# A change to a kernel

A Trainium2 kernel in raw Bass. Each change is traced through the code before it is run; then its result is given, and at the end why.

## The inputs

From the reference program:

~~~python
kernel_name = 'mk_gnn_resnorm_d4_gnn_r8_b9cd20'
~~~

The reference program's inputs, by name, type and shape:

~~~text
x: float32 [6250, 96]
src: int32 [106250]
dst: int32 [106250]
edge_attr_4: float32 [106250, 4]
edge_weight: float32 [106250]
L0_gnn_W1: float32 [96, 96]
L0_gnn_b1: float32 [96]
L0_gnn_W2: float32 [96, 96]
L0_gnn_b2: float32 [96]
L1_gnn_Wl1: float32 [96, 96]
L1_gnn_bl1: float32 [96]
L1_gnn_Wr1: float32 [96, 96]
L1_gnn_Wl2: float32 [96, 96]
L1_gnn_bl2: float32 [96]
L1_gnn_Wr2: float32 [96, 96]
L2_gnn_mlp_w: float32 [96, 192]
L2_gnn_mlp_b: float32 [96]
L3_gnn_W_node: float32 [96, 96]
L3_gnn_b_node: float32 [96]
L3_gnn_g_node: float32 [96]
L3_gnn_beta_node: float32 [96]
L3_gnn_W_edge: float32 [4, 96]
L3_gnn_b_edge: float32 [96]
L3_gnn_g_edge: float32 [96]
L3_gnn_beta_edge: float32 [96]
L3_gnn_W_msg: float32 [288, 96]
L3_gnn_b_msg: float32 [96]
L3_gnn_g_msg: float32 [96]
L3_gnn_beta_msg: float32 [96]
~~~

## The kernel

This version passes the check below. Parts that the changes do not touch are left out, as marked.

~~~python
import concourse.bass as bass
from concourse import mybir
from contextlib import ExitStack
def build(nc, x, pairs, weight_rows, edges, tails, mats_dram, rows_dram, bias_rows, cols, w_edge, out, N, E, F, FE):
    mats = list(mats_dram)
    fp32, bf16, fp16, i32 = mybir.dt.float32, mybir.dt.bfloat16, mybir.dt.float16, mybir.dt.int32
    ALU, ACT, AX = mybir.AluOpType, mybir.ActivationFunctionType, mybir.AxisListType
    P, U = 128, 8
    GE = P * U
    NG = -(-E // GE)
    NG += -NG % 4
    NT = NG * U
    FT, RT = E // P, E % P
    NPAD_E = NG * GE - E
    NB = -(-N // P)
    CB = 7
    assert NB % CB == 0 and F % 32 == 0 and F < P and RT
    NCH = NB // CB
    CW = CB * P
    NP = NB * P
    AW = NP + P
    MAXK = -(-N // P) + 1
    WIN, WIN_MUL, WIN_SHIFT = 80, 205, 14
# ... lines 24 to 28 left out
    WN, VW = 5, 25
    NV, NVT = 10, N // (10 * WN)
    BW = VW * WN
# ... lines 32 to 35 left out
    NBLK, GFIRST = 39, 80
    NODE0 = NBLK * BW
    NGATH = NG - GFIRST
    NTILE = NBLK * VW
    GT = GFIRST * U
    assert NODE0 <= N and NGATH > 0
    WBLK, WFIRST = 20, 40
# ... lines 43 to 47 left out
    with ctx:
        def sb(name, shape, dt=fp32):
            return ctx.enter_context(nc.sbuf_tensor(name, shape, dt))
        def pb(name, shape, dt=fp32):
            return ctx.enter_context(nc.psum_tensor(name, shape, dt))
        def sem(name):
            return ctx.enter_context(nc.semaphore(name))
        table = nc.dram_tensor("table", (NP, F), fp32, kind="Internal").ap()
        qtable = nc.dram_tensor("qtable", (AW, 3 * F), bf16, kind="Internal").ap()
        degrow = nc.dram_tensor("degrow", (NB, P), fp32, kind="Internal").ap()
# ... lines 58 to 66 left out
        X = sb("X", [P, NB, F])
        TAB = sb("TAB", [P, NB, F])
        aggX = sb("aggX", [F + 1, AW])
        aggT = aggX[0:F, :]
        spare = sb("spare", [P, NP])
        rT = spare[0:F, :]
# ... lines 73 to 80 left out
        ident = sb("ident", [P, P])
# ... lines 82 to 86 left out
        eps_col = sb("eps_col", [P, 1])
# ... lines 88 to 108 left out
        est = sb("est", [F, 2])
        msq = sb("msq", [F, 1])
# ... lines 111 to 115 left out
        work = [work_all[:, i * CB * P:(i + 1) * CB * P] for i in range(4)]
        ARENA = 82272 // 4
# ... lines 118 to 128 left out
        first = Carve(0, 4 * ARENA)
# ... lines 130 to 151 left out
        second = Carve(0, 4 * ARENA)
# ... lines 153 to 191 left out
        R = [tail[:, t_at:t_at + F], R1]
# ... lines 193 to 198 left out
        ps45 = pb("ps45", [P, 8, P])
        ps67 = pb("ps67", [P, 8, P])
        ps6 = ps67[:, 0:4, :].rearrange("p b n -> p (b n)")
        ps7 = ps67[:, 4:8, :].rearrange("p b n -> p (b n)")
        psA = [ps01, ps23]
        def mat(name):
            return M[0:F, mats.index(name), :]
        def bias(name):
            return brow[0:1, bias_rows.index(name), :]
        def cvec(name):
            return col[:, cols.index(name):cols.index(name) + 1]
        def flat(ap):
            return ap.rearrange("p a b -> p (a b)")
        class Chain:
            def __init__(self, eng, semaphore, base, length):
                self.eng, self.sem, self.base, self.length, self.n = eng, semaphore, base, length, 0
            def __call__(self, ins):
                self.n += 1
                ins.then_inc(self.sem, 1)
                self.eng.wait_ge(self.sem, self.base + self.n)
            def done(self):
                assert self.n == self.length, (self.n, self.length)
# ... lines 221 to 227 stand in the diff
        ea_h = [ea6[:, :, h * KE:(h + 1) * KE].rearrange("p g (c u f) -> p g c (u f)", c=PARTS, f=FE) for h in range(2)]
        NW = NV * NVT
# ... lines 230 to 268 left out
        step = {}
        with nc.Block() as block:
            @block.vector
            def _(eng):
# ... lines 273 to 323 left out
                f_out = f_far[:, 0:NT - GT]
# ... lines 325 to 401 left out
            def _(eng):
# ... lines 403 to 413 left out
                eng.affine_select(out=ident[:, :], in_=ident[:, :], compare_op=ALU.not_equal, fill=1.0,
                                  base=0, pattern=[[-1, P]], channel_multiplier=1).then_inc(s_const, 1)
# ... lines 416 to 423 left out
                for sel, lo, hi in ((0, 0, 3 * CU), (1, 3 * CU, 5 * CU), (2, 5 * CU, 6 * CU)):
                    eng.affine_select(out=rowsel[:, sel:sel + 1], in_=rowsel[:, sel:sel + 1], compare_op=ALU.is_ge, fill=0.0,
                                      base=-lo, pattern=[[0, 1]], channel_multiplier=1).then_inc(s_sel, 1)
# ... lines 427 to 554 left out
        centre, squared, sd_up = sem("centre"), sem("squared"), sem("sd_up")
# ... lines 556 to 613 left out
        with nc.Block() as block:
# ... lines 615 to 634 left out
                def load(m):
                    g = m % NBLK
                    eng.wait_ge(applied, block_end(m - 3))
                    eng.dma_start(flat(blk[m % 3]), blocks_dram[g:g + 1, :, :].rearrange("a p c -> (a p) c")).then_inc(blk_in[m % 3], 16)
# ... lines 639 to 920 left out
                def first(r, c):
                    k = (r - 1) * NCH + c
                    b, t = slice(c * CB, (c + 1) * CB), tt3[c % 2]
                    base = {1: 0, 2: 3, 3: 1, 4: 3}
                    link = Chain(eng, e_link, sum(NCH * base[i] for i in range(1, r)) + c * base[r], base[r])
                    eng.wait_ge(prod, k + 1)
                    got_ps = psA[c % 2][:, 0:CB, 0:F]
                    if r in (2, 4) and c > 1:
                        eng.wait_ge(rows_up, r * NCH + c - 1)
                    if r == 1:
                        nc.vector.scalar_tensor_tensor(out=TAB[:, b, :], in0=got_ps, scalar=0.0, in1=bc(dinv2[:, b]),
                                                       op0=ALU.max, op1=ALU.mult).then_inc(rows_up, 1)
                        eng.wait_ge(rows_up, NCH + c + 1)
                        eng.sem_inc(prod_read, 1)
                    elif r == 2:
                        nc.vector.scalar_tensor_tensor(out=t, in0=got_ps, scalar=0.0, in1=bc(dinv[:, b]), op0=ALU.max, op1=ALU.mult).then_inc(prod_read, 1)
                        eng.wait_ge(prod_read, k + 1)
                        link(nc.vector.tensor_tensor(t, t, X[:, b, :], ALU.add))
                    else:
                        nc.vector.tensor_tensor(t, got_ps, bc(rdeg[:, b]), ALU.mult).then_inc(prod_read, 1)
                        eng.wait_ge(prod_read, k + 1)
                        link(nc.vector.tensor_tensor(t, t, RB[:, b, :], ALU.add))
                    if r == 3:
                        nc.vector.tensor_scalar(TAB[:, b, :], t, 0.0, None, ALU.max).then_inc(rows_up, 1)
                    elif r != 1:
                        link(nc.vector.tensor_reduce(s1[c % 2], t, AX.X, ALU.add))
                        link(nc.vector.tensor_scalar(s1[c % 2], s1[c % 2], -1.0 / F, None, ALU.mult))
                        eng.sem_inc(centre, 1)
                    link.done()
                    if r in (2, 3):
                        nc.vector.memset(aggT[:, c * CW:(c + 1) * CW], 0.0).then_inc(zeroed, 1)
# ... lines 952 to 1047 left out
            def _(eng):
# ... lines 1049 to 1057 left out
                def count(c):
# ... lines 1059 to 1117 left out
                def product(r, c):
                    k = (r - 1) * NCH + c
                    if c >= 2:
                        eng.wait_ge(prod_read, k - 1)
                    elif r > 1:
                        eng.wait_ge(prod_read, (r - 1) * NCH)
                    if r == 1 and c == 0:
                        eng.wait_ge(deg_sd, 2)
                    for j in range(CB):
                        b = c * CB + j
                        out_ps = psA[c % 2][:, j, 0:F]
                        if r < 3:
                            last = nc.tensor.matmul(out_ps, aggX[:, b * P:(b + 1) * P], M[:, mats.index(LAYER[r]), :], start=True, stop=True)
                        else:
                            last = nc.tensor.matmul(out_ps, aggT[:, b * P:(b + 1) * P], mat(LAYER[r]), start=True, stop=True)
                    last.then_inc(prod, 1)
# ... lines 1134 to 1145 left out
                for r in range(1, ROUNDS):
                    for p in range(NU):
# ... lines 1148 to 1151 left out
                        if is_block:
                            m = (r - 1) * NBLK + i
                            if r == 1:
                                eng.wait_ge(evac, EV * (i + 1))
                                tiles = list(range((i + 2) * VW, (i + 3) * VW)) if i + 2 < NBLK else []
                            else:
                                eng.wait_ge(blk_in[m % 3], 16 * (m // 3 - (NBLK - m % 3 + 2) // 3 + 1))
                                tiles = []
# ... lines 1160 to 1204 left out
        k_link = sem("k_link")
# ... lines 1206 to 1211 left out
        wapplied = sem("wapplied")
        BUILT0, EVAC0, HOT0 = NTILE, NBLK * EV, (ROUNDS - 1) * NGATH
# ... lines 1214 to 1220 stand in the diff
        ws_rel, ws_w, ok_col = small[:, 40:41], small[:, 48:49], small[:, 56:57]
        sum_ps = ps6[0:F, 0:P]
        ea_ps2 = ps7[0:KE, 0:P].bitcast(bf16).rearrange("p (h e) -> p h e", h=2)
        er_banks = ps45
# ... lines 1225 to 1228 left out
        STEPS = PT + NB
# ... lines 1230 to 1239 left out
        def ln_first(link, tt3, s1):
            link(nc.vector.tensor_reduce(s1, tt3, AX.X, ALU.add))
            link(nc.vector.tensor_scalar(s1, s1, -1.0 / F, None, ALU.mult))
        def stddev(eng, tt3, s1, v1, root):
            eng.wait_ge(nd_var, root + 1)
            for j in range(CB):
                last = nc.scalar.activation(sq3[:, j, :], tt3[:, j, :], ACT.Square, bias=s1[:, j:j + 1], accum_out=v1[:, j:j + 1])
            last.then_inc(nd_sq, 1)
            eng.wait_ge(nd_sq, root + 1)
            eng.sem_inc(loop_gate, 1)
            nc.scalar.activation(v1, v1, ACT.Sqrt, bias=eps_col[:, 0:1], scale=1.0 / F).then_inc(nd_sd, 1)
# ... lines 1251 to 1257 left out
        with nc.Block() as block:
            @block.gpsimd
            def _(eng):
                S = strays(eng)
                with eng.Fori(0, S) as i:
                    n = i + S * (ROUNDS - 1)
                    eng.wait_ge(l_sum, n + S)
                    nc.gpsimd.tensor_copy(l_idx_sb[:, :], flat(idx_all[:, :, :])[:, bass.ds(i % NT, 1)]).then_inc(l_idx, 1)
                    eng.wait_ge(l_idx, n + 1)
                    eng.sem_inc(loop_gate, 1)
                    eng.indirect_dma_start(
                        out=wrows[NROW - 1][:, 0, :], out_offset=None, in_=table[:, :],
                        in_offset=bass.IndirectOffsetOnAxis(ap=l_idx_sb[:, 0:1], axis=0)).then_inc(ws_rows, 16)
                for k in range(NWG):
# ... lines 1272 to 1275 left out
                    eng.sem_inc(loop_gate, 1)
                    for u in range(U):
                        eng.indirect_dma_start(
# ... lines 1279 to 1285 stand in the diff
                    eng.wait_ge(eaT_ps, EPC * (i - 1))
                    eng.dma_start(ea_ring[i % 2].rearrange("p g c -> p (g c)"), ea6_dram[:, i * EPC * 2 * KE:(i + 1) * EPC * 2 * KE]).then_inc(ea_in[i % 2], 16)
                eng.wait_ge(wapplied, PAIRS)
                eng.dma_start(ea6.rearrange("p g c -> p (g c)"), ea6_dram[:, :]).then_inc(s_rest, 16)
                for c in range(NCH):
                    eng.wait_ge(p_p, c + 1)
                    eng.dma_start(table[c * CW:(c + 1) * CW, :].rearrange("(b p) f -> p b f", p=P), TAB[:, c * CB:(c + 1) * CB, :]).then_inc(p_tab, 16)
                eng.wait_ge(p_tab, 16 * NCH)
            @block.scalar
            def _(eng):
                def new_rows(c):
                    eng.wait_ge(p_T, c + 1)
                    if c >= 2:
                        eng.wait_ge(p_pmm, c - 1)
                    nc.scalar.activation(newT[c % 2][0:F, :], flat(ps45[0:F, 0:CB, :]), ACT.Copy).then_inc(p_xT, 1)
                def source_operands(c):
                    eng.wait_ge(p_pmm, c + 1)
                    nc.scalar.activation(TAB[:, c * CB:(c + 1) * CB, :], ps67[:, 0:CB, 0:F], ACT.Copy).then_inc(p_p, 1)
# ... lines 1304 to 1319 left out
                def edge_sums(e):
# ... lines 1321 to 1325 left out
                    nc.scalar.activation(er_out[0:F, :], flat(er_banks[0:F, :, :]), ACT.Relu,
                                         bias=cvec("b_edge"), accum_out=erst[e % 2][:, 0:1]).then_inc(er_relu, 1)
# ... lines 1328 to 1349 left out
            def _(eng):
# ... lines 1351 to 1388 left out
                def stray_sums():
                    eng.sem_inc(loop_gate, 1)
                    with eng.Fori(0, S) as i:
# ... lines 1392 to 1397 left out
                        at = eng.value_load(basek_i[0:1, bass.ds(t // U, 1)], min_val=0, max_val=NP)
# ... lines 1399 to 1406 left out
                def into_nodes(k, dense):
                    at = eng.value_load(group_base[0:1, WFIRST + k:WFIRST + k + 1], min_val=0, max_val=NP)
# ... lines 1409 to 1450 left out
                def first(c):
                    link = Chain(eng, nd_link, max(4 * c - 1, 0), 3)
                    t = ttr[c % 2]
                    eng.wait_ge(nd_sum, c + 1)
                    if c > 1:
                        eng.wait_ge(nd_out, c - 1)
                    link(nc.vector.tensor_tensor(t, psA[c % 2][:, 0:CB, 0:F], RB[:, c * CB:(c + 1) * CB, :], ALU.add))
                    eng.sem_inc(nd_read, 1)
                    ln_first(link, t, s1r[c % 2])
                    eng.sem_inc(nd_var, 1)
                    link.done()
                def second(c):
                    link = Chain(eng, nd_link, min(4 * c + 6, 4 * NCH - 1), 1)
                    ln_second(eng, link, lambda j: X[:, c * CB + j, :], ttr[c % 2], s1r[c % 2], v1r[c % 2], c).then_inc(nd_out, 1)
# ... lines 1465 to 1472 left out
            def _(eng):
# ... lines 1474 to 1569 left out
                def turn_result(c):
                    eng.wait_ge(nd_out, c + 1)
                    if c:
                        eng.wait_ge(p_xT, c)
                    for j in range(CB):
                        last = nc.tensor.transpose(ps45[0:F, j, :], X[:, c * CB + j, :], ident[:, :])
                    last.then_inc(p_T, 1)
                def source_product(c):
                    eng.wait_ge(p_xT, c + 1)
                    if c:
                        eng.wait_ge(p_p, c)
                    for j in range(CB):
                        last = nc.tensor.matmul(ps67[:, j, 0:F], newT[c % 2][0:F, j * P:(j + 1) * P], mat("Wsrc"), start=True, stop=True)
                    last.then_inc(p_pmm, 1)
# ... lines 1584 to 1587 left out
                for c in range(NCH):
                    turn_result(c)
# ... lines 1590 to 1620 stand in the diff
            if engine == "vector":
                link = Chain(eng, bn_link, 0, EDGE_LINKS)
                link(nc.vector.tensor_scalar(bcol(6), cvec("b_edge"), 0.0, None, ALU.max))
                link(nc.vector.tensor_tensor(bcol(7), bcol(6), bcol(6), ALU.mult))
                link(nc.vector.scalar_tensor_tensor(out=est[:, 0:1], in0=bcol(6), scalar=-float(NPAD_E), in1=est[:, 0:1],
# ... lines 1626 to 1632 stand in the diff
                link.done()
        EDGE_LINKS = BN_LINKS + 6
        qparts = [t[:, :].bitcast(bf16)[:, 0:CB * 3 * F].rearrange("p (b t f) -> p b t f", t=3, f=F) for t in (big, big3)]
        qst3 = [t[:, :].bitcast(bf16)[:, 0:CB * 3 * F].rearrange("p (b c) -> p b c", c=3 * F) for t in (big, big3)]
        qf = TAB[:, 0:CB, :]
        qpad = flat(oh[0]).bitcast(bf16)[:, 0:3 * F]
        nodesT = [work[2], work[3]]
        p_mm, p_q, p_r = sem("p_mm"), sem("p_q"), sem("p_r")
# ... lines 1641 to 1644 left out
        assert NWG % NROW == 0
        MSG0 = NG + 24
        names = "oh ohb eaT eaTs ohT ohTs er ers pre hs relu sq msq".split()
        q = {name: sem(f"q_{name}") for name in names}
        q_win = [sem("q_win0"), sem("q_win1")]
        q_pass, f_stat, f_deg = sem("q_pass"), sem("f_stat"), sem("f_deg")
        tabf = TAB[:, :, :].rearrange("p b f -> p (b f)")
        UF = U * F
        h32, hsum = [tabf[:, r * UF:(r + 1) * UF] for r in range(2)], big3[:, 0:UF]
        sqbuf = [work[1 + r][:, 0:UF].rearrange("p (u f) -> p u f", f=F) for r in range(2)]
        UW = U * WIN
        oh32 = [o.rearrange("p (u n) -> p u n", n=WIN) for o in (
            flat(oh[0])[:, 0:UW], flat(oh[1])[:, 0:UW], *(tabf[:, 2 * UF + i * UW:2 * UF + (i + 1) * UW] for i in range(2)))]
        ohb = [tabf[:, 2 * UF + 2 * UW:2 * UF + 3 * UW].bitcast(bf16)[:, r * UW:(r + 1) * UW].rearrange("p (u n) -> p u n", n=WIN) for r in range(2)]
# ... lines 1659 to 1664 stand in the diff
                K = passes(eng)
                with eng.Fori(0, K) as k:
                    for g in range(NG):
                        eng.wait_ge(q["hs"], k * NG + max(g - 1, 2))
                        eng.sem_inc(loop_gate, 1)
                        for u in range(U):
                            eng.indirect_dma_start(
                                out=rows[g % NROW][:, u, :], out_offset=None, in_=table[:, :],
                                in_offset=bass.IndirectOffsetOnAxis(ap=idx_all[:, g, u:u + 1], axis=0)).then_inc(gathered[g % NROW], 16)
            @block.sync
            def _(eng):
                K = passes(eng)
                eng.wait_ge(p_split, 1)
                for r in range(2):
                    eng.dma_start(qtable[NP + r * (P // 2):NP + (r + 1) * (P // 2), :], qpad[r * (P // 2):(r + 1) * (P // 2), :]).then_inc(m_q[r], 16)
                for c in range(NCH):
                    eng.wait_ge(p_split, c + 2)
# ... lines 1682 to 1688 stand in the diff
                    eng.sem_inc(loop_gate, 1)
                    for g in range(NG):
                        at = eng.value_load(basek_i[0:1, g:g + 1], min_val=0, max_val=NP)
                        eng.wait_ge(q["pre"], k * NG + g + 1)
                        eng.dma_start(qwin[g % 2][0:WIN, :], qtable[bass.ds(at, WIN), :]).then_inc(q_win[g % 2], 16)
            @block.scalar
            def _(eng):
                K = passes(eng)
                edge_constants("scalar", eng)
                def node_rows(c):
                    eng.wait_ge(p_T, NCH + c + 1)
                    if c >= 2:
                        eng.wait_ge(p_mm, c - 1)
# ... lines 1702 to 1721 stand in the diff
                    def wait(name, g):
                        eng.wait_ge(q[name], k * NG + g + 3)
                    def operands(g, r):
                        wait("eaT", g)
                        nc.scalar.activation(eaT[r][:, :, :], ea_ps, ACT.Copy).then_inc(q["eaTs"], 1)
                    def features(g, r):
                        wait("er", g)
                        wait("pre", g - 1)
                        nc.scalar.activation(big[0:F, :], flat(ps01[0:F, :, :]), ACT.Relu, bias=cvec("b_edge")).then_inc(q["ers"], 1)
                    def messages(g, r):
                        wait("hs", g)
                        eng.wait_ge(summed, k * NG + MSG0 + g + 3)
                        nc.scalar.activation(h32[r], hsum, ACT.Relu).then_inc(q["relu"], 1)
                        wait("relu", g)
                        nc.scalar.activation(flat(sqbuf[r]), h32[r], ACT.Square).then_inc(q["sq"], 1)
                    def narrow_hots(g, s):
                        wait("oh", g)
                        wait("ohT", g - 2)
                        nc.scalar.activation(flat(ohb[s % 2]), flat(oh32[s]), ACT.Copy).then_inc(q["ohb"], 1)
                    for g in range(2):
# ... lines 1742 to 1759 stand in the diff
                nc.vector.tensor_copy(bias_bc[:, :], ps45[:, 0, 0:F]).then_inc(p_q, 1)
                eng.wait_ge(p_q, 1)
                def target_operands(c):
                    hi, mid, lo = (qparts[c % 2][:, :, part, :] for part in range(3))
                    link = Chain(eng, p_link, c * 4, 4)
                    eng.wait_ge(p_qmm, c + 1)
                    link(nc.vector.tensor_tensor(qf, ps45[:, 0:CB, 0:F], bias_bc[:, :].unsqueeze(1).to_broadcast([P, CB, F]), ALU.add))
                    eng.sem_inc(p_q, 1)
# ... lines 1768 to 1771 left out
                    link.done()
                    nc.vector.tensor_tensor(lo, qf, mid, ALU.subtract).then_inc(p_split, 1)
# ... lines 1774 to 1794 stand in the diff
                    vlink(nc.vector.tensor_scalar(work[0][:, 0:NG * U], flat(dstrel[:, :, :]), iotak[:, 0:1], float(WIN), ALU.subtract, ALU.is_lt))
                    vlink(nc.vector.tensor_tensor(flat(w_all[:, :, :]), flat(w_all[:, :, :]), work[0][:, 0:NG * U], ALU.mult))
                    vlink.done()
                    eng.sem_inc(q_pass, 1)
# ... lines 1799 to 1816 left out
                    def accumulate_sums(g, r):
                        add = accumulate(eng, aggT, g, (ps6, ps7)[r][0:F, 0:WIN])
                        eng.wait_ge(summed, k * NG + MSG0 + g + 5)
                        eng.wait_ge(acc_done, k * NG + MSG0 + g + 2)
# ... lines 1821 to 1845 stand in the diff
                K = passes(eng)
                eng.sem_inc(summed, MSG0 - NWG + 4)
                edge_constants("tensor", eng)
                def turn_nodes(c):
                    if c >= 2:
                        eng.wait_ge(p_xT, NCH + c - 1)
                    for j in range(CB):
                        last = nc.tensor.transpose(psA[c % 2][0:F, j, :], X[:, c * CB + j, :], ident[:, :])
                    last.then_inc(p_T, 1)
                def products(c):
                    eng.wait_ge(p_xT, NCH + c + 1)
                    eng.wait_ge(p_q, c + 1)
                    for j in range(CB):
                        last = nc.tensor.matmul(ps45[:, j, 0:F], nodesT[c % 2][0:F, j * P:(j + 1) * P], mat("Wdst"), start=True, stop=True)
                    last.then_inc(p_qmm, 1)
                    if c:
                        eng.wait_ge(p_r, c)
# ... lines 1863 to 1875 left out
                with eng.Fori(0, K) as k:
# ... lines 1877 to 1893 left out
                    def preact(g, r, half):
# ... lines 1895 to 1898 left out
                        for u in range(U):
                            nc.tensor.matmul(ps23[:, u, 0:F], big[0:F, u * P:(u + 1) * P], mat("Wfeat"), start=True, stop=False)
                            for part in range(3):
# ... lines 1902 to 1916 stand in the diff
                        last.then_inc(summed, 1)
                    def step(g):
                        if g + 1 < NG:
                            preact(g + 1, (g + 1) % 2, (g + 1) // 2)
                        if g + 2 < NG:
                            operands(g + 2, (g + 2) % 4)
                        sums(g, g % 4)
                    operands(0, 0)
                    preact(0, 0, 0)
# ... lines 1926 to 2024 stand in the diff
                eng.wait_ge(f_dma, 16 * (NCH + 1))
MATS = ["L0W1", "L0W2", "L1Wl1T", "L1Wr1T", "L1Wl2T", "L1Wr2T", "L2WaT", "L2WbT", "Wnode", "Wsrc", "Wdst", "Wfeat"]
ROWS = ["L0b1", "L0b2", "L1bl1", "L1bl2", "L2b", "b_msg"]
COLS = ["b_edge", "g_edge", "beta_edge", "b_node", "g_node", "beta_node", "g_msg", "beta_msg"]
def kernel(**inputs):
# ... lines 2030 to 2033 left out
    N, F = a["x"].shape
    E, FE = a["edge_attr_4"].shape
# ... lines 2036 to 2042 left out
    for part in ("edge", "node", "msg"):
# ... lines 2044 to 2047 left out
    def given(name, array):
        array = np.ascontiguousarray(array)
        arrays[f"in_{name}"] = array
        return nc.dram_tensor(f"in_{name}", array.shape, mybir.dt.from_np(array.dtype), kind="ExternalInput").ap()
    x = given("x", a["x"])
    P = 128
# ... lines 2054 to 2067 left out
~~~

## The check

Each version is built for the chip and then run in the instruction-level simulator with its race detector on. The run must end, and the outputs must be finite and agree with the reference within bounds. A version can fail by a data race, a semaphore race, a deadlock, NaN or inf, wrong values, a read of memory that it has not written, or a refusal by the build. The simulator fills memory that was never written with NaN and refuses most reads of bytes that still belong to an earlier tile. The race detector takes semaphore waits and drains, with what follows from them, as order. Queue order serves between TensorE's matmuls and transposes, except in the row-tile case below; on another engine it does not order a compute instruction's write after an earlier compute instruction's read, whatever the distance. It also counts as data races, when nothing orders them, two engines on one PSUM bank and 32-partition quadrant, reads included; two matmuls from different row tiles of one tiling mode into one bank and quadrant; and two Pool instructions in which different Q7 cores both read or both write the same 16 partitions, the cores being counted from each operand's start partition. A wait on an engine's compute instruction covers its earlier compute instructions. Most reads of SBUF or PSUM bytes last written under another tensor's name are refused, padding included.

## Change 1, to the kernel above

~~~diff
--- before.py
+++ after.py
@@ -221,7 +221,7 @@
         loop_gate = sem("loop_gate")
         s_pad, s_dst, s_src, s_ea, s_w, s_const = sem("s_pad"), sem("s_dst"), sem("s_src"), sem("s_ea"), sem("s_w"), sem("s_const")
         s_sel, s_mask, s_pe, s_dve = sem("s_sel"), sem("s_mask"), sem("s_pe"), sem("s_dve")
-        s_act, s_less, s_split, s_ea6, s_bias = sem("s_act"), sem("s_less"), sem("s_split"), sem("s_ea6"), sem("s_bias")
+        s_act, s_less, s_ea6, s_bias = sem("s_act"), sem("s_less"), sem("s_ea6"), sem("s_bias")
         tabf = TAB[:, :, :].rearrange("p b f -> p (b f)")
         dst_i = tabf[:, 0:NT].bitcast(i32)
         ea_rest = tabf[:, NT:NT * (FE + 1)].rearrange("p (g c) -> p g c", c=U * FE)
@@ -1214,7 +1214,7 @@
         ws_rows = sem("ws_rows")
         xT = work[2]
         newT = [work[0], work[2]]
-        p_T, p_xT, p_pmm, p_p, p_tab, p_ones = sem("p_T"), sem("p_xT"), sem("p_pmm"), sem("p_p"), sem("p_tab"), sem("p_ones")
+        p_T, p_xT, p_pmm, p_p, p_tab = sem("p_T"), sem("p_xT"), sem("p_pmm"), sem("p_p"), sem("p_tab")
         sq3 = big3[:, 0:CB * F].rearrange("p (b f) -> p b f", f=F)
         ttr = [work[1][:, 0:CB * F].rearrange("p (b f) -> p b f", f=F), work[3][:, 0:CB * F].rearrange("p (b f) -> p b f", f=F)]
         s1r, v1r = [small[:, 0:CB], small[:, 8:8 + CB]], [small[:, 16:16 + CB], small[:, 24:24 + CB]]
@@ -1279,7 +1279,7 @@
                             out=wrows[k % NROW][:, u, :], out_offset=None, in_=table[:, :],
                             in_offset=bass.IndirectOffsetOnAxis(ap=idx_all[:, WFIRST + k, u:u + 1], axis=0)).then_inc(gathered[k % NROW], 16)
                 eng.wait_ge(nd_read, NCH)
-                nc.gpsimd.memset(spare[F:F + 2, :], 1.0).then_inc(p_ones, 1)
+                nc.gpsimd.memset(spare[F:F + 1, :], 1.0)
             @block.sync
             def _(eng):
                 for i in range(2, NG // EPC):
@@ -1590,31 +1590,31 @@
                     if c + 2 < NCH:
                         result_product(c + 2)
                     source_product(c)
-        bn = sb("bn", [F, 24])
+        bn = sb("bn", [F, 40])
         bn_sd, bn_pe, bn_link = sem("bn_sd"), sem("bn_pe"), sem("bn_link")
         BN_LINKS = 9
         def bcol(i):
             return bn[:, i:i + 1]
-        def batchnorm(eng, link, total, square, count, gamma, beta, at, n):
+        def batchnorm(eng, link, total, square, count, gamma, beta, at, var_up, sd_up, n):
             mean, var, tmp, scale, shift = bcol(at + 2), bcol(at + 3), bcol(at + 4), bcol(at), bcol(at + 1)
             link(nc.vector.tensor_scalar(mean, total, 1.0 / count, None, ALU.mult))
             link(nc.vector.tensor_scalar(var, square, 1.0 / count, None, ALU.mult))
             link(nc.vector.tensor_tensor(tmp, mean, mean, ALU.mult))
             link(nc.vector.tensor_tensor(var, var, tmp, ALU.subtract))
             link(nc.vector.tensor_scalar(var, var, 0.0, None, ALU.max))
-            eng.sem_inc(bn_var, 1)
-            eng.wait_ge(bn_sd, n + 1)
+            eng.sem_inc(var_up, 1)
+            eng.wait_ge(sd_up, n + 1)
             link(nc.vector.reciprocal(var, var))
             link(nc.vector.tensor_tensor(scale, var, cvec(gamma), ALU.mult))
             link(nc.vector.tensor_tensor(tmp, mean, scale, ALU.mult))
             link(nc.vector.tensor_tensor(shift, cvec(beta), tmp, ALU.subtract))
-        def batch_stddev(eng, at, n):
-            eng.wait_ge(bn_var, n + 1)
-            nc.scalar.activation(bcol(at + 3), bcol(at + 3), ACT.Sqrt, bias=eps_col[0:F, 0:1]).then_inc(bn_sd, 1)
+        def batch_stddev(eng, at, var_up, sd_up, n):
+            eng.wait_ge(var_up, n + 1)
+            nc.scalar.activation(bcol(at + 3), bcol(at + 3), ACT.Sqrt, bias=eps_col[0:F, 0:1]).then_inc(sd_up, 1)
         bn_var = sem("bn_var")
         def edge_constants(engine, eng):
             if engine == "scalar":
-                batch_stddev(eng, 0, 0)
+                batch_stddev(eng, 0, bn_var, bn_sd, 0)
             if engine == "tensor":
                 eng.wait_ge(bn_link, BN_LINKS + 4)
                 nc.tensor.matmul(ps23[0:1, 0, 0:F], bcol(1), mat("Wfeat"), start=True, stop=True).then_inc(bn_pe, 1)
@@ -1626,7 +1626,7 @@
                                                     op0=ALU.mult, op1=ALU.add))
                 link(nc.vector.scalar_tensor_tensor(out=est[:, 1:2], in0=bcol(7), scalar=-float(NPAD_E), in1=est[:, 1:2],
                                                     op0=ALU.mult, op1=ALU.add))
-                batchnorm(eng, link, est[:, 0:1], est[:, 1:2], E, "g_edge", "beta_edge", 0, 0)
+                batchnorm(eng, link, est[:, 0:1], est[:, 1:2], E, "g_edge", "beta_edge", 0, bn_var, bn_sd, 0)
                 eng.wait_ge(bn_pe, 1)
                 link(nc.vector.tensor_tensor(crow[0:1, :], ps23[0:1, 0, 0:F], bias("b_msg"), ALU.add))
                 link(nc.vector.tensor_scalar(mat("Wfeat"), mat("Wfeat"), bcol(0), None, ALU.mult))
@@ -1659,6 +1659,17 @@
         ohT_sb = big2[0:WIN, :].bitcast(bf16)[:, 0:GE].rearrange("p (u e) -> p u e", e=P)
         ohT_ps = ps45[0:WIN, 0:4, :].rearrange("p b n -> p (b n)").bitcast(bf16).rearrange("p (u e) -> p u e", e=P)
         ea_ps = ps45[0:KE, 4, :].bitcast(bf16).rearrange("p (h e) -> p h e", h=2)
+        NODE_SQ, NODE_BN, NODE_MM, NODE_TILES = 4, 12, 14, 3
+        NADD = -(-NB // NODE_TILES)
+        NODE_AT = {NODE_MM + 2 * i: i for i in range(NADD)}
+        assert NODE_SQ + NCH < NODE_BN and max(NODE_AT) + 1 < NG
+        nb_var, nb_sd, nb_link, nf_add = sem("nb_var"), sem("nb_sd"), sem("nb_link"), sem("nf_add")
+        NB_LINKS = BN_LINKS + 5
+        sq_scratch = tabf[0:F, 2 * UF + 3 * UW:2 * UF + 3 * UW + CW]
+        assert 2 * UF + 3 * UW + CW <= NB * F
+        node_cols, nodes_scale = work[3][0:F, 2 * F:3 * F + 1], work[3][0:F + 1, F:2 * F]
+        node_ps = [t[:, P + 1:P + 1 + NODE_TILES * F].rearrange("p (b f) -> p b f", f=F) for t in (ps6, ps7)]
+        first_pass = bcol(38)
         with nc.Block() as block:
             @block.gpsimd
             def _(eng):
@@ -1682,7 +1693,7 @@
                     eng.dma_start(qtable[c * CW:(c + 1) * CW, :].rearrange("(b p) f -> p b f", p=P), qst3[c % 2]).then_inc(m_q[c % 2], 16)
                 for r in range(2):
                     eng.wait_ge(m_q[r], Q_STORED[r])
-                eng.dma_start(spare[F:F + 1, 0:NP], degrow.rearrange("(a b) p -> a (b p)", a=1)).then_inc(f_deg, 16)
+                eng.dma_start(aggX[F:F + 1, 0:NP], degrow.rearrange("(a b) p -> a (b p)", a=1)).then_inc(f_deg, 16)
                 eng.wait_ge(f_deg, 16)
                 with eng.Fori(0, K) as k:
                     eng.wait_ge(q_pass, k + 1)
@@ -1702,20 +1713,19 @@
                     nc.scalar.activation(nodesT[c % 2][0:F, :], flat(psA[c % 2][0:F, 0:CB, :]), ACT.Copy).then_inc(p_xT, 1)
                 def node_features(c):
                     eng.wait_ge(p_mm, c + 1)
-                    nc.scalar.activation(rT[:, c * CW:c * CW + 4 * P], ps6[0:F, :], ACT.Relu, bias=cvec("b_node"))
-                    nc.scalar.activation(rT[:, c * CW + 4 * P:(c + 1) * CW], ps7[0:F, 0:CW - 4 * P], ACT.Relu,
-                                         bias=cvec("b_node")).then_inc(p_r, 1)
+                    w = min(CW, N - c * CW) - 4 * P
+                    if w < CW - 4 * P:
+                        nc.scalar.activation(rT[:, c * CW + 4 * P + w:(c + 1) * CW], ps7[0:F, w:CW - 4 * P], ACT.Relu, bias=cvec("b_node"))
+                    nc.scalar.activation(rT[:, c * CW:c * CW + 4 * P], ps6[0:F, :], ACT.Relu, bias=cvec("b_node"),
+                                         accum_out=bcol(24 + 2 * c))
+                    nc.scalar.activation(rT[:, c * CW + 4 * P:c * CW + 4 * P + w], ps7[0:F, 0:w], ACT.Relu, bias=cvec("b_node"),
+                                         accum_out=bcol(25 + 2 * c)).then_inc(p_r, 1)
                 for c in range(NCH):
                     node_rows(c)
                     if c:
                         node_features(c - 1)
                 node_features(NCH - 1)
                 eng.wait_ge(p_r, NCH)
-                for c in range(NCH):
-                    w = min(CW, N - c * CW)
-                    nc.scalar.activation(work[1][0:F, 0:w], rT[:, c * CW:c * CW + w], ACT.Square, accum_out=bn[:, 16 + c:17 + c]).then_inc(f_stat, 1)
-                    eng.wait_ge(f_stat, c + 1)
-                batch_stddev(eng, 8, 1)
                 eng.wait_ge(m_q[0], Q_STORED[0])
                 eng.sem_inc(loop_gate, 1)
                 with eng.Fori(0, K) as k:
@@ -1742,18 +1752,27 @@
                         narrow_hots(g, g)
                         operands(g, g)
                         features(g, g)
+                    def node_squares(c):
+                        w = min(CW, N - c * CW)
+                        eng.wait_ge(f_stat, k * NCH + c + 1)
+                        nc.scalar.activation(sq_scratch[:, 0:w], rT[:, c * CW:c * CW + w], ACT.Square, accum_out=bcol(16 + c)).then_inc(f_stat, 1)
                     for g in range(NG):
                         messages(g, g % 2)
                         if g + 2 < NG:
                             narrow_hots(g + 2, (g + 2) % 4)
                             operands(g + 2, g % 2)
                             features(g + 2, g % 2)
+                        if NODE_SQ <= g < NODE_SQ + NCH:
+                            node_squares(g - NODE_SQ)
+                        if g == NODE_BN:
+                            batch_stddev(eng, 8, nb_var, nb_sd, k)
             @block.vector
             def _(eng):
                 K = passes(eng)
                 for name in names:
                     eng.sem_inc(q[name], 2)
                 eng.sem_inc(acc_done, MSG0 - NWG + 2)
+                eng.sem_inc(f_stat, 1)
                 nc.vector.memset(qpad, 0.0).then_inc(p_split, 1)
                 edge_constants("vector", eng)
                 eng.wait_ge(bn_pe, 2)
@@ -1774,21 +1793,15 @@
                     eng.wait_ge(p_split, c + 2)
                 for c in range(NCH):
                     target_operands(c)
-                link = Chain(eng, k_link, 11, 3)
+                link = Chain(eng, k_link, 11, 4)
                 link(nc.vector.tensor_copy(iotak[:, :], iota0[:, :]))
                 link(nc.vector.tensor_copy(base_run[0:1, :], base_row[0:1, :]))
                 link(nc.vector.memset(msq[:, :], 0.0))
-                link.done()
-                eng.wait_ge(p_r, NCH)
-                link = Chain(eng, bn_link, EDGE_LINKS, BN_LINKS + 2)
-                link(nc.vector.tensor_reduce(bcol(15), rT[:, 0:N], AX.X, ALU.add))
-                eng.wait_ge(f_stat, NCH)
-                link(nc.vector.tensor_reduce(bcol(23), bn[:, 16:16 + NCH], AX.X, ALU.add))
-                batchnorm(eng, link, bcol(15), bcol(23), N, "g_node", "beta_node", 8, 1)
+                link(nc.vector.memset(first_pass, 1.0))
                 link.done()
                 eng.wait_ge(m_q[1], Q_STORED[1])
                 with eng.Fori(0, K) as k:
-                    link = Chain(eng, k_link, k * 3 + 14, 3)
+                    link = Chain(eng, k_link, k * 4 + 15, 4)
                     start_pass(link)
                     vlink = Chain(eng, v_link, k * 3, 3)
                     vlink(nc.vector.tensor_scalar(flat(w_all[:, :, :]), flat(dstrel[:, :, :]), iotak[:, 0:1], 0.0, ALU.subtract, ALU.is_ge))
@@ -1821,25 +1834,46 @@
                         add().then_inc(acc_done, 1)
                         wait("msq", g - 1)
                         nc.vector.tensor_tensor(msq[:, :], msq[:, :], (ps6, ps7)[r][0:F, P:P + 1], ALU.add).then_inc(q["msq"], 1)
-                    def step(g):
+                    def node_norm():
+                        nlink = Chain(eng, nb_link, k * NB_LINKS, NB_LINKS)
+                        nlink(nc.vector.tensor_reduce(bcol(15), bn[:, 24:24 + 2 * NCH], AX.X, ALU.add))
+                        eng.wait_ge(f_stat, k * NCH + NCH + 1)
+                        nlink(nc.vector.tensor_reduce(bcol(23), bn[:, 16:16 + NCH], AX.X, ALU.add))
+                        batchnorm(eng, nlink, bcol(15), bcol(23), N, "g_node", "beta_node", 8, nb_var, nb_sd, k)
+                        nlink(nc.vector.tensor_scalar(node_cols[:, 0:F], ident[0:F, 0:F], bcol(8), first_pass, ALU.mult, ALU.mult))
+                        nlink(nc.vector.tensor_scalar(node_cols[:, F:F + 1], bcol(9), first_pass, None, ALU.mult))
+                        return nlink
+                    def node_add(i):
+                        tiles = slice(i * NODE_TILES, min(NB, (i + 1) * NODE_TILES))
+                        nc.vector.tensor_tensor(X[:, tiles, :], X[:, tiles, :], node_ps[(NODE_MM + 2 * i) % 2][:, 0:tiles.stop - tiles.start, :], ALU.add).then_inc(nf_add, 1)
+                    def step(g, nlink):
                         r = g % 2
                         add_rows(g)
                         if g + 2 < NG:
                             hots(g + 2, (g + 2) % 4, free=g < 2)
                         if g:
                             accumulate_sums(g - 1, 1 - r)
+                        if g - 1 in NODE_AT:
+                            node_add(NODE_AT[g - 1])
                         if g + 2 < NG:
                             transposed(g + 2, r)
+                        if g == NODE_BN:
+                            return node_norm()
+                        if g == NODE_BN + 2:
+                            nlink(nc.vector.tensor_copy(nodes_scale, node_ps[(NODE_BN + 1) % 2][0:F + 1, 0, :]))
+                            nlink.done()
                     hots(0, 0, free=True)
                     hots(1, 1, free=True)
                     transposed(0, 0)
                     transposed(1, 1)
+                    nlink = None
                     for g in range(NG):
-                        step(g)
+                        nlink = step(g, nlink) or nlink
                     accumulate_sums(NG - 1, 1)
                     eng.wait_ge(acc_done, k * NG + MSG0 + (NG + 2))
                     wait("msq", NG - 1)
                     end_pass(link)
+                    link(nc.vector.memset(first_pass, 0.0))
                     link.done()
             @block.tensor
             def _(eng):
@@ -1902,15 +1936,27 @@
                                 last = nc.tensor.matmul(ps23[:, u, 0:F], ohT_sb[:, u, :], qwin[r][0:WIN, part * F:(part + 1) * F],
                                                         start=False, stop=part == 2)
                         last.then_inc(q["pre"], 1)
+                    def node_result(i):
+                        if i == 0:
+                            eng.wait_ge(nb_link, k * NB_LINKS + NB_LINKS)
+                        for j, b in enumerate(range(i * NODE_TILES, min(NB, (i + 1) * NODE_TILES))):
+                            nc.tensor.matmul(node_ps[(NODE_MM + 2 * i) % 2][:, j, :], spare[0:F + 1, b * P:(b + 1) * P], nodes_scale, start=True, stop=True)
                     def sums(g, s):
                         r = s % 2
                         wait("relu", g)
                         wait("sq", g)
+                        if g - 2 in NODE_AT:
+                            eng.wait_ge(nf_add, k * NADD + NODE_AT[g - 2] + 1)
                         wait("msq", g - 2)
                         eng.wait_ge(acc_done, k * NG + MSG0 + g + 1)
                         ps = (ps6, ps7)[r]
                         for u in range(U):
                             nc.tensor.matmul(ps[0:F, 0:WIN], h32[r][:, u * F:(u + 1) * F], oh32[s][:, u, :], start=(u == 0), stop=(u == U - 1))
+                        if g == NODE_BN + 1:
+                            eng.wait_ge(nb_link, k * NB_LINKS + NB_LINKS - 1)
+                            nc.tensor.transpose(node_ps[r][0:F + 1, 0, :], node_cols, ident[0:F, 0:F])
+                        if g in NODE_AT:
+                            node_result(NODE_AT[g])
                         for u in range(U):
                             last = nc.tensor.matmul(ps[0:F, P:P + 1], sqbuf[r][:, u, :], w_all[:, g, u:u + 1],
                                                     start=(u == 0), stop=(u == U - 1))
@@ -1926,99 +1972,76 @@
                     operands(1, 1)
                     for g in range(NG):
                         step(g)
-        f_link, f_in, f_T, f_out, f_dma, f_free, f_d = sem("f_link"), sem("f_in"), sem("f_T"), sem("f_out"), sem("f_dma"), sem("f_free"), sem("f_d")
-        f_read, f_ext = sem("f_read"), sem("f_ext")
+        f_link, f_T, f_out, f_dma, f_d = sem("f_link"), sem("f_T"), sem("f_out"), sem("f_dma"), sem("f_d")
+        f_read, f_half = sem("f_read"), sem("f_half")
         root0, FIRST, LAST = roots[0], 1 + LN_FIRST, LN_SECOND
-        PER = FIRST + LAST
+        FINAL_LINKS = BN_LINKS + 5
         ot = [big[:, 0:CB * F].rearrange("p (b f) -> p b f", f=F), big2[:, 0:CB * F].rearrange("p (b f) -> p b f", f=F)]
-        tabw = TAB[:, :, :].rearrange("p b f -> p (b f)")
-        part = [[tabw[0:F + 2 * n, (2 * r + n) * CW:(2 * r + n + 1) * CW] for n in range(2)] for r in range(2)]
         ttf = [work[1][:, 0:CB * F].rearrange("p (b f) -> p b f", f=F), work[2][:, 0:CB * F].rearrange("p (b f) -> p b f", f=F)]
-        sums_scale, nodes_scale = work[3][0:F, 0:F], work[3][0:F + 2, F:2 * F]
-        scale_cols = work[3][0:F, 2 * F:3 * F + 2]
+        sums_scale, scale_cols = work[3][0:F + 1, 0:F], work[3][0:F, 2 * F:3 * F + 1]
+        HALF_N = N // 2
         with nc.Block() as block:
             @block.scalar
             def _(eng):
-                batch_stddev(eng, 0, 2)
-                def load(c, r):
-                    eng.wait_ge(f_T, c + 1)
-                    eng.sem_inc(loop_gate, 1)
-                    nc.scalar.activation(part[r][0], aggT[:, bass.ds(c * CW, CW)], ACT.Copy)
-                    nc.scalar.activation(part[r][1], spare[0:F + 2, bass.ds(c * CW, CW)], ACT.Copy).then_inc(f_in, 1)
-                load(0, 0)
-                with eng.Fori(0, NCH // 2) as i:
-                    for d in range(2):
-                        c, r = i * 2 + (1 + d), (1 + d) % 2
-                        load(c, r)
-                        stddev(eng, ttf[1 - r], s1r[1 - r], v1r[1 - r], c + (root0 - 1))
-                stddev(eng, ttf[0], s1r[0], v1r[0], NCH - 1 + root0)
+                nc.scalar.activation(spare[0:F, 0:HALF_N], aggT[:, 0:HALF_N], ACT.Relu, accum_out=bcol(39)).then_inc(f_half, 1)
+                batch_stddev(eng, 0, bn_var, bn_sd, 1)
+                for c in range(NCH):
+                    stddev(eng, ttf[c % 2], s1r[c % 2], v1r[c % 2], c + root0)
             @block.vector
             def _(eng):
-                eng.sem_inc(f_out, 2)
-                link = Chain(eng, bn_link, EDGE_LINKS + BN_LINKS + 2, BN_LINKS + 6)
-                link(nc.vector.tensor_reduce(bcol(14), aggT[:, 0:N], AX.X, ALU.add))
-                batchnorm(eng, link, bcol(14), msq[:, :], E, "g_msg", "beta_msg", 0, 2)
-                link(nc.vector.tensor_scalar(scale_cols[:, 0:F], ident[0:F, 0:F], bcol(8), None, ALU.mult))
+                link = Chain(eng, bn_link, EDGE_LINKS, FINAL_LINKS)
+                link(nc.vector.tensor_reduce(bcol(14), aggT[:, HALF_N:N], AX.X, ALU.add))
+                eng.wait_ge(f_half, 1)
+                link(nc.vector.tensor_tensor(bcol(14), bcol(14), bcol(39), ALU.add))
+                batchnorm(eng, link, bcol(14), msq[:, :], E, "g_msg", "beta_msg", 0, bn_var, bn_sd, 1)
+                link(nc.vector.tensor_scalar(scale_cols[:, 0:F], ident[0:F, 0:F], bcol(0), None, ALU.mult))
                 link(nc.vector.tensor_copy(scale_cols[:, F:F + 1], bcol(1)))
-                link(nc.vector.tensor_copy(scale_cols[:, F + 1:F + 2], bcol(9)))
                 eng.sem_inc(f_d, 1)
-                link(nc.vector.tensor_scalar(sums_scale, ident[0:F, 0:F], bcol(0), None, ALU.mult))
-                eng.wait_ge(f_ext, 1)
-                link(nc.vector.tensor_copy(nodes_scale, ps6[0:F + 2, 0:F]))
+                eng.wait_ge(bn_pe, 3)
+                link(nc.vector.tensor_copy(sums_scale, ps6[0:F + 1, 0:F]))
                 link.done()
                 eng.sem_inc(f_d, 1)
-                eng.sem_inc(f_read, 2)
-                def first(c, r, base):
-                    link = Chain(eng, f_link, base, FIRST)
-                    eng.wait_ge(f_T, c + 3)
-                    eng.wait_ge(f_out, c + 1)
-                    link(nc.vector.tensor_tensor(ttf[r], psA[r][:, 0:CB, 0:F], X[:, bass.ds(c * CB, CB), :], ALU.add))
+                def first(c):
+                    link = Chain(eng, f_link, c * FIRST + max(c - 1, 0) * LAST, FIRST)
+                    eng.wait_ge(f_T, c + 1)
+                    if c >= 2:
+                        eng.wait_ge(f_out, c - 1)
+                    link(nc.vector.tensor_tensor(ttf[c % 2], psA[c % 2][:, 0:CB, 0:F], X[:, c * CB:(c + 1) * CB, :], ALU.add))
                     eng.sem_inc(f_read, 1)
-                    ln_first(link, ttf[r], s1r[r])
+                    ln_first(link, ttf[c % 2], s1r[c % 2])
                     eng.sem_inc(nd_var, 1)
                     link.done()
-                def second(c, r, base):
-                    link = Chain(eng, f_link, base, LAST)
-                    eng.wait_ge(f_free, c + 1)
+                def second(c):
+                    r = c % 2
+                    link = Chain(eng, f_link, min(c + 2, NCH) * FIRST + c * LAST, LAST)
+                    if c >= 2:
+                        eng.wait_ge(f_dma, 16 * (c - 1))
                     ln_second(eng, link, lambda j: ot[r][:, j, :], ttf[r], s1r[r], v1r[r], c + root0).then_inc(f_out, 1)
                     link.done()
-                first(0, 0, 0)
-                with eng.Fori(0, NCH // 2) as i:
-                    for d in range(2):
-                        c, r = i * 2 + (1 + d), (1 + d) % 2
-                        first(c, r, c * PER - LAST)
-                        second(c - 1, 1 - r, c * PER + (FIRST - LAST))
-                second(NCH - 1, 0, (NCH - 1) * PER + FIRST)
+                first(0)
+                for c in range(1, NCH):
+                    first(c)
+                    second(c - 1)
+                second(NCH - 1)
             @block.tensor
             def _(eng):
-                eng.sem_inc(f_T, 2)
                 eng.wait_ge(f_d, 1)
-                nc.tensor.transpose(ps6[0:F + 2, 0:F], scale_cols, ident[0:F, 0:F]).then_inc(f_ext, 1)
+                nc.tensor.transpose(ps6[0:F + 1, 0:F], scale_cols, ident[0:F, 0:F]).then_inc(bn_pe, 1)
                 eng.wait_ge(f_d, 2)
-                def product(c, r):
-                    eng.wait_ge(f_in, c + 1)
-                    eng.wait_ge(f_read, c + 1)
+                for c in range(NCH):
+                    if c >= 2:
+                        eng.wait_ge(f_read, c - 1)
                     for j in range(CB):
-                        a, b = (x[:, j * P:(j + 1) * P] for x in part[r])
-                        nc.tensor.matmul(psA[r][:, j, 0:F], a, sums_scale, start=True, stop=False)
-                        last = nc.tensor.matmul(psA[r][:, j, 0:F], b, nodes_scale, start=False, stop=True)
+                        b = c * CB + j
+                        last = nc.tensor.matmul(psA[c % 2][:, j, 0:F], aggX[:, b * P:(b + 1) * P], sums_scale, start=True, stop=True)
                     last.then_inc(f_T, 1)
-                product(0, 0)
-                with eng.Fori(0, NCH // 2) as i:
-                    for d in range(2):
-                        product(i * 2 + (1 + d), (1 + d) % 2)
             @block.sync
             def _(eng):
-                eng.sem_inc(f_free, 2)
-                def store(c, r):
-                    eng.wait_ge(f_out, c + 3)
-                    eng.dma_start(out[bass.ds(c * CW, CW), :].rearrange("(b p) f -> p b f", p=P), ot[r]).then_inc(f_dma, 16)
-                    eng.wait_ge(f_dma, c * 16 + 16)
-                    eng.sem_inc(f_free, 1)
-                with eng.Fori(0, NCH // 2) as i:
-                    for r in range(2):
-                        store(i * 2 + r, r)
-                eng.wait_ge(f_out, NCH + 2)
+                for c in range(NCH - 1):
+                    eng.wait_ge(f_out, c + 1)
+                    eng.dma_start(out[c * CW:(c + 1) * CW, :].rearrange("(b p) f -> p b f", p=P), ot[c % 2]).then_inc(f_dma, 16)
+                    eng.wait_ge(f_dma, 16 * (c + 1))
+                eng.wait_ge(f_out, NCH)
                 o = (NCH - 1) * CW
                 eng.dma_start(out[o:(NB - 1) * P, :].rearrange("(b p) f -> p b f", p=P), ot[0][:, 0:CB - 1, :]).then_inc(f_dma, 16)
                 eng.dma_start(out[(NB - 1) * P:N, :], ot[0][0:N - (NB - 1) * P, CB - 1, :]).then_inc(f_dma, 16)
~~~

### Trace

1. The hunks in order:
   - Hunk 1 drops `s_split`, and hunk 2 drops `p_ones`.
   - Hunk 3 has gpsimd set only row F of `spare` to 1.0, with no increment.
   - Hunks 4-5 widen `bn` to 40 columns and give `batchnorm` and `batch_stddev` their semaphores as arguments.
   - Hunk 6 adds the node schedule: `nb_*`, `nf_add`, `sq_scratch` in `tabf`, `node_cols` and `nodes_scale` in `work[3]`, `node_ps` in ps6/ps7, and `first_pass`.
   - Hunk 7 loads degrees into `aggX[F:F+1]`. Hunk 8 takes node sums by `accum_out`.
   - Hunks 9-11 put squares, deviation, normalization and the X addition into the message loop. Hunk 12 adds tensor work in `sums`.
   - Hunk 13 rewrites the final block without runtime loops.

2. Sizes. The old final loop runs c from 1 to 2*(NCH//2), so NCH is odd. With NODE0 = 4875 <= N, NCH = 7 and NB = 49 fit the printed numbers. Three tiles per bank and the scratch assert suit F = 96: 129 + 3*96 = 417 <= 512. Scratch starts at 2*768 + 3*640 = 3456 and ends at 4352 <= 49*96 = 4704. `h32`, `oh32` and `ohb` all end at 3456, so scratch is disjoint from them.

3. `bn` columns: edge 0-7, node 8-12, 14 and 15, squares 16-22, total 23, sums 24-37, `first_pass` 38, half sum 39. Nothing overlaps. `bn[:, 24:38]` is written in full: c = 0 writes 24 and 25, c = 6 writes 36 and 37. The added space is 64 bytes a partition.

4. Does vector read columns 24-37 before scalar wrote them, now that its `wait_ge(p_r, NCH)` is gone? Scalar itself waits `p_r` at NCH before its loop. Vector reaches `node_norm` in step 12, after `accumulate_sums(11)` waited on `summed`. Tensor's `sums` waited on scalar's `relu` and `sq` there. Those follow the feature writes, so the order holds.

5. `f_stat`: vector adds 1 at the start. In pass 0 square c waits c+1, so c=0 waits 1, c=3 waits 4 and c=6 waits 7; vector waits 8. Pass k shifts all by 7. Each wait needs every earlier increment, so no other increment can meet it. Each square also follows the previous write of `sq_scratch`.

6. Chain lengths. `batchnorm` has 5 + 4 = 9 links. The node chain has two reduces, 9, two column writes and one copy: 14 = `BN_LINKS + 5`. The edge chain is 4 + 9 + 2 = 15. The final chain is reduce, add, 9, two columns, copy = 14, from base 15. `k_link` now starts at 11 with 4 links, then 15 + 4k with one more memset per pass. All agree on the printed lines. `Chain` has no length method, so `step(...) or nlink` keeps the object.

7. Can step 12 lock up? Vector finishes `add_rows(12)`, `hots(14)`, `accumulate_sums(11)` and `transposed(14)`, then waits `nb_sd`. Scalar reaches `batch_stddev` after `messages(12)`, which needs `hs` 12 and `summed` for group 10, and after operands and features of group 14. Those need tensor's `preact(13)` and `operands(14)`, both before `sums(12)`. Nothing there needs `node_norm` finished. Tensor waits link 13 only in `sums(13)`.

8. The fourteenth link is made in vector step 14. Before it, `transposed(16)` needs `operands(16)`, which tensor issues in its step 14 before `sums(14)`. `accumulate_sums(13)` needs `sums(13)`, already past. Tensor then waits link 14 in `sums(14)`, so no cycle forms.

9. Could `sums(15)` write ps7 while vector still copies `nodes_scale` from it? The `msq` and `acc_done` waits for group 13 both precede the copy and would not cover it. However, tensor's earlier `sums(14)` calls `node_result(0)`, which waits for all 14 links, the copy among them. That closes the gap.

10. Node tiles: groups 14, 16, ..., 46 carry i = 0..16, always in ps6. Vector adds tile set i in step g+1, after the `summed` wait, whose increment follows the node matmuls. Tensor's next ps6 write is `sums(g+2)`, which waits `nf_add` k*17 + i + 1 before any matmul. At g = 16 it waits 1, at g = 30 it waits 8, and at g = 48 it waits 17. Between them `sums(g+1)` writes ps7, a different bank. The last set is one tile, 48:49.

11. Accumulation bits: the 0:80 group has closed before the transpose or node matmuls start. Each node matmul starts and stops alone, and column 128 starts its own group afterwards. The Trainium skill (PSUM) says `first_mm` clears bits over bank and quadrants but not data, so the finished sums survive.

12. Operands: `node_cols` [96, 97] transposes to [97, 96], and `nodes_scale` is [97, 96]. `spare[0:97]` holds Relu rows including the pad columns, written separately without the accumulator, plus the ones row. Degrees now go to `aggX`, so the ones row survives. The memset lies in an earlier block. The printed `p_ones` had no visible waiter, and its order to tensor comes through the block boundary.

13. X is written in the loop. Tensor's `turn_nodes` reads finished before `p_qmm`, on which vector waited for every c. Later passes would add twice, but `first_pass` is set to 0 after pass 0, making both columns zero. The memset follows the chained reads.

14. Final block: row F of `sums_scale` is the message shift, multiplied by the degree row of `aggX`, which sync loaded and waited for. The half sum uses Relu on sums of Relu values, so it equals the plain sum; columns 0:HALF_N and HALF_N:N cover N. The earlier printed waits bring `bn_pe` to 2, and the transpose brings 3.

15. Final ring: `first(2)` waits `f_out` 1, with base 3*FIRST - FIRST + LAST, matching two firsts and one second. `product(2)` waits `f_read` 1. `second(6)` waits `f_dma` 80, covering store 4 of `ot[0]`. Six loop stores and two tail stores give 16*8, the final wait.

16. Semaphores: five names go (`s_split`, `p_ones`, `f_in`, `f_free`, `f_ext`) and five come (`nb_var`, `nb_sd`, `nb_link`, `nf_add`, `f_half`), so the number is unchanged.

17. No fault is found. The riskiest new access is the ps7 copy into `nodes_scale`, closed by `eng.wait_ge(nb_link, k * NB_LINKS + NB_LINKS)` in `node_result(0)`. Left-out lines touching `work[3]` or `k_link` remain a residual risk. The forecast is a pass.

Verdict before the run: it passes the check (chance of passing: 83 in 100).

### Result

The version passed the check. It also gave the right result on a Trainium2 chip.

## Why change 1 passed

A near version failed with a data race:

~~~text
PsumBankConflict: PSUM bank conflict (core 0): PE WRITE(ps45) and the earlier DVE READ(ps45) both use PSUM bank 5, partitions 0-31, and nothing orders them: the earlier instruction is DVE instruction #4249 and engine PE is only synchronized with DVE instructions through #4238.
Prior Instruction I-42444 : DVE TensorTensor wait:S[nf_mm]>=R[DVE_tmp_42441] out=[dt.float32@X_set:[[4704, 128], [1, 288]]] in=[dt.float32@X_set:[[4704, 128], [1, 288]], dt.float32@ps45_set+640:[[1024, 128], [128, 3], [1, 96]]] op=AluOpType.add  update:S[nf_add]++1
[cut]
~~~

From that version to this one:

~~~diff
--- before.py
+++ after.py
@@ -1664,10 +1664,10 @@
         NODE_AT = {NODE_MM + 2 * i: i for i in range(NADD)}
         assert NODE_SQ + NCH < NODE_BN and max(NODE_AT) + 1 < NG
-        nb_var, nb_sd, nb_link, nb_T, nf_mm, nf_add = sem("nb_var"), sem("nb_sd"), sem("nb_link"), sem("nb_T"), sem("nf_mm"), sem("nf_add")
+        nb_var, nb_sd, nb_link, nf_add = sem("nb_var"), sem("nb_sd"), sem("nb_link"), sem("nf_add")
         NB_LINKS = BN_LINKS + 5
         sq_scratch = tabf[0:F, 2 * UF + 3 * UW:2 * UF + 3 * UW + CW]
         assert 2 * UF + 3 * UW + CW <= NB * F
         node_cols, nodes_scale = work[3][0:F, 2 * F:3 * F + 1], work[3][0:F + 1, F:2 * F]
-        node_ps = ps45[:, 5:8, :]
+        node_ps = [t[:, P + 1:P + 1 + NODE_TILES * F].rearrange("p (b f) -> p b f", f=F) for t in (ps6, ps7)]
         first_pass = bcol(38)
         with nc.Block() as block:
@@ -1843,12 +1843,9 @@
                         nlink(nc.vector.tensor_scalar(node_cols[:, 0:F], ident[0:F, 0:F], bcol(8), first_pass, ALU.mult, ALU.mult))
                         nlink(nc.vector.tensor_scalar(node_cols[:, F:F + 1], bcol(9), first_pass, None, ALU.mult))
-                        eng.wait_ge(nb_T, k + 1)
-                        nlink(nc.vector.tensor_copy(nodes_scale, node_ps[0:F + 1, 0, 0:F]))
-                        nlink.done()
+                        return nlink
                     def node_add(i):
                         tiles = slice(i * NODE_TILES, min(NB, (i + 1) * NODE_TILES))
-                        eng.wait_ge(nf_mm, k * NADD + i + 1)
-                        nc.vector.tensor_tensor(X[:, tiles, :], X[:, tiles, :], node_ps[:, 0:tiles.stop - tiles.start, 0:F], ALU.add).then_inc(nf_add, 1)
-                    def step(g):
+                        nc.vector.tensor_tensor(X[:, tiles, :], X[:, tiles, :], node_ps[(NODE_MM + 2 * i) % 2][:, 0:tiles.stop - tiles.start, :], ALU.add).then_inc(nf_add, 1)
+                    def step(g, nlink):
                         r = g % 2
                         add_rows(g)
@@ -1862,11 +1859,15 @@
                             transposed(g + 2, r)
                         if g == NODE_BN:
-                            node_norm()
+                            return node_norm()
+                        if g == NODE_BN + 2:
+                            nlink(nc.vector.tensor_copy(nodes_scale, node_ps[(NODE_BN + 1) % 2][0:F + 1, 0, :]))
+                            nlink.done()
                     hots(0, 0, free=True)
                     hots(1, 1, free=True)
                     transposed(0, 0)
                     transposed(1, 1)
+                    nlink = None
                     for g in range(NG):
-                        step(g)
+                        nlink = step(g, nlink) or nlink
                     accumulate_sums(NG - 1, 1)
                     eng.wait_ge(acc_done, k * NG + MSG0 + (NG + 2))
@@ -1936,8 +1937,15 @@
                                                         start=False, stop=part == 2)
                         last.then_inc(q["pre"], 1)
+                    def node_result(i):
+                        if i == 0:
+                            eng.wait_ge(nb_link, k * NB_LINKS + NB_LINKS)
+                        for j, b in enumerate(range(i * NODE_TILES, min(NB, (i + 1) * NODE_TILES))):
+                            nc.tensor.matmul(node_ps[(NODE_MM + 2 * i) % 2][:, j, :], spare[0:F + 1, b * P:(b + 1) * P], nodes_scale, start=True, stop=True)
                     def sums(g, s):
                         r = s % 2
                         wait("relu", g)
                         wait("sq", g)
+                        if g - 2 in NODE_AT:
+                            eng.wait_ge(nf_add, k * NADD + NODE_AT[g - 2] + 1)
                         wait("msq", g - 2)
                         eng.wait_ge(acc_done, k * NG + MSG0 + g + 1)
@@ -1945,16 +1953,13 @@
                         for u in range(U):
                             nc.tensor.matmul(ps[0:F, 0:WIN], h32[r][:, u * F:(u + 1) * F], oh32[s][:, u, :], start=(u == 0), stop=(u == U - 1))
+                        if g == NODE_BN + 1:
+                            eng.wait_ge(nb_link, k * NB_LINKS + NB_LINKS - 1)
+                            nc.tensor.transpose(node_ps[r][0:F + 1, 0, :], node_cols, ident[0:F, 0:F])
+                        if g in NODE_AT:
+                            node_result(NODE_AT[g])
                         for u in range(U):
                             last = nc.tensor.matmul(ps[0:F, P:P + 1], sqbuf[r][:, u, :], w_all[:, g, u:u + 1],
                                                     start=(u == 0), stop=(u == U - 1))
                         last.then_inc(summed, 1)
-                    def node_result(i):
-                        if i == 0:
-                            eng.wait_ge(nb_link, k * NB_LINKS + NB_LINKS)
-                        else:
-                            eng.wait_ge(nf_add, k * NADD + i)
-                        for j, b in enumerate(range(i * NODE_TILES, min(NB, (i + 1) * NODE_TILES))):
-                            last = nc.tensor.matmul(node_ps[:, j, 0:F], spare[0:F + 1, b * P:(b + 1) * P], nodes_scale, start=True, stop=True)
-                        last.then_inc(nf_mm, 1)
                     def step(g):
                         if g + 1 < NG:
@@ -1963,9 +1968,4 @@
                             operands(g + 2, (g + 2) % 4)
                         sums(g, g % 4)
-                        if g == NODE_BN:
-                            eng.wait_ge(nb_link, k * NB_LINKS + NB_LINKS - 1)
-                            nc.tensor.transpose(node_ps[0:F + 1, 0, 0:F], node_cols, ident[0:F, 0:F]).then_inc(nb_T, 1)
-                        if g in NODE_AT:
-                            node_result(NODE_AT[g])
                     operands(0, 0)
                     preact(0, 0, 0)
~~~

The easiest place to break is the reuse of a PSUM bank that vector still reads. In the near version `node_ps = ps45[:, 5:8, :]` shared bank 5 with `ea_ps = ps45[0:KE, 4, :]`. The message names the vector add reading `ps45_set+640` (slot 5) and a later TensorE write to ps45, likely the `ea_ps` write of `operands`. There `eng.wait_ge(nf_add, k * NADD + i)` stood only in the next `node_result`, after further `operands` calls, so TensorE was synchronized only through #4238 while the read was #4249. The rule comes from the check and the message: two engines on one bank and quadrant need an order, whatever the columns. The PSUM page says the same of the chip.

Here `node_ps` lies in ps6 and ps7, columns 129 to 416, beside the group's sums. The node matmuls precede the `summed` increment that vector awaits. After `node_add` in step g+1, the next writer of ps6 is `sums(g+2)`, held by `eng.wait_ge(nf_add, k * NADD + NODE_AT[g - 2] + 1)` before its first matmul; `sums(g+1)` uses ps7. The single copy out of ps7 is closed by `eng.wait_ge(nb_link, k * NB_LINKS + NB_LINKS)` in `sums(14)`, ahead of `sums(15)`. The near version on a chip: not run.

The trace in hindsight. The forecast was right. Steps 9 and 10 decided it: they find both waits that hold back the next TensorE write to each bank. Step 2 is false where it says "`h32`, `oh32` and `ohb` all end at 3456": in `tabf`, `h32` ends at 1536, the `oh32` parts at 2816, and only `ohb` at 3456. The disjointness it concluded still holds. The result settles the doubt of step 17 about left-out lines on `work[3]` and `k_link` for this input. Steps 7 and 8 lean partly on left-out bodies of `add_rows`, `transposed` and `operands`, and step 12 on unprinted lines for the absence of a `p_ones` waiter.

To carry over. When matrix results are parked in spare columns of a PSUM bank, list every TensorE write to that whole bank and check that the first one after each vector read waits for that read, not just the next write to the same columns.
